# A change to a kernel

A Trainium2 kernel in raw Bass. Each change is traced through the code before it is run; then its result is given, and at the end why.

## The inputs

From the reference program:

~~~python
kernel_name = 'mk_conv_preact_d4_conv_nhwc256_0eda12'
~~~

The reference program's inputs, by name, type and shape:

~~~text
x: float32 [8, 32, 32, 256]
L0_conv_Wq: float32 [256, 256]
L0_conv_Wk: float32 [256, 256]
L0_conv_Wv: float32 [256, 256]
L0_conv_Wo: float32 [256, 256]
L0_conv_ln_g: float32 [32]
L0_conv_ln_b: float32 [32]
L1_conv_W_up: float32 [1024, 256]
L1_conv_conv_w: float32 [512, 1, 4]
L1_conv_conv_b: float32 [512]
L1_conv_Wq: float32 [128, 4, 4]
L1_conv_Wk: float32 [128, 4, 4]
L1_conv_Wv: float32 [128, 4, 4]
L1_conv_W_i: float32 [8, 1536]
L1_conv_b_i: float32 [8]
L1_conv_W_f: float32 [8, 1536]
L1_conv_b_f: float32 [8]
L1_conv_norm_w: float32 [512]
L1_conv_skip: float32 [512]
L1_conv_W_down: float32 [256, 512]
L2_conv_qkv_w: float32 [768, 256]
L2_conv_qkv_b: float32 [768]
L2_conv_proj_w: float32 [256, 256]
L2_conv_proj_b: float32 [256]
L2_conv_rpb: float32 [8, 13, 13]
L3_conv_w_qkv: float32 [768, 256]
L3_conv_w_qn: float32 [32]
L3_conv_w_kn: float32 [32]
L3_conv_w_wp: float32 [16, 256]
L3_conv_b_wp: float32 [16]
L3_conv_w_on: float32 [256]
L3_conv_w_out: float32 [256, 256]
~~~

## The kernel

This version passes the check below. Parts that the changes do not touch are left out, as marked.

~~~python
import concourse.bass as bass
from concourse import mybir
from contextlib import ExitStack
import numpy as np
F32 = mybir.dt.float32
BF16 = mybir.dt.bfloat16
ALU = mybir.AluOpType
ACT = mybir.ActivationFunctionType
AX = mybir.AxisListType
B, SIDE, C = 8, 32, 256
T = SIDE * SIDE
P = 128
NT = T // P
HALVES = C // P
ROWS = P // SIDE
NH = 8
HD = C // NH
BANK = 512
INNER = 512
DH = INNER // NH
IT = INNER // P
TAPS = 4
WIN = 7
NEG = -1.0e30
MASKW = (2 * (NT - 1) * ROWS + ROWS) * SIDE
class Layer:
    def __init__(self, nc, ctx, tag):
        self.nc, self.ctx, self.tag, self.sems = nc, ctx, tag, []
        self.ps = ctx.enter_context(nc.psum_tensor(tag + "_psum", [P, 8 * BANK], F32))
    def sb(self, name, shape, dt=F32):
        return self.ctx.enter_context(self.nc.sbuf_tensor(self.tag + "_" + name, shape, dt))
    def sem(self, name):
        s = self.ctx.enter_context(self.nc.semaphore(self.tag + "_" + name))
        self.sems.append(s)
        return s
    def barrier_and_clear(self):
        nums = sorted(s.num for s in self.sems)
        starts = [n for n in nums if n - 1 not in nums]
        ends = [n + 1 for n in nums if n + 1 not in nums]
        for first, end in zip(starts, ends):
            self.nc.all_engine_barrier(sems_to_clear=range(first, end))
class Chain:
    def __init__(self, sem):
        self.sem, self.n = sem, 0
    def restart(self):
        self.n = 0
# ... lines 47 to 68 left out
    by_row = np.repeat(1.0 / np.sqrt(line), HD, 0).reshape(HALVES, P, SIDE)
# ... lines 70 to 99 left out
    c["dist"] = np.tile(np.where(inside, np.sqrt(dr * dr + dc * dc), 0.0), (NH, 1)).astype(f)
    c["outside"] = np.tile(np.where(inside, 0.0, NEG), (1, STEP)).astype(f)
# ... lines 102 to 112 left out
    shape = (9, TILE, TILE, KEYS, KEYS)
# ... lines 114 to 119 left out
def groupnorm(nc, L, g, x_in, xn, bank, b, load=None):
# ... lines 121 to 123 left out
            def _(sp):
                sp.dma_start(x_in[:, :, :], load[b, :, :, :]).then_inc(g.loaded, 16)
# ... lines 126 to 153 left out
        def _(pe):
            pe.wait_ge(g.chan, 1)
            nc.tensor.matmul(bank[:, 0:2 * HALVES], g.group_mean[:, :],
                             g.mv[:, :, :].rearrange("p h k -> p (h k)"), start=True, stop=True).then_inc(g.group, 1)
        @block.scalar
        def _(act):
            act.wait_ge(g.var, 1)
            nc.scalar.activation(g.root[:, :], g.sq[:, :], ACT.Sqrt).then_inc(g.sd, 1)
class Norm:
    def __init__(self, L, v):
        self.v = v
        self.stats = L.sb("gn_stats", [P, HALVES, T // BANK, 6])
        self.mv = L.sb("gn_mean_var", [P, HALVES, 2])
        self.gm = L.sb("gn_group", [P, 2 * HALVES])
        self.sq = L.sb("gn_sq", [P, HALVES])
        self.root = L.sb("gn_root", [P, HALVES])
        self.rstd = L.sb("gn_rstd", [P, HALVES])
        self.shift = L.sb("gn_shift", [P, HALVES])
        self.group_mean = L.sb("gn_group_mean", [P, P])
        self.loaded = L.sem("gn_loaded")
        self.chan = L.sem("gn_channel_stats")
        self.group = L.sem("gn_group_stats")
        self.var = L.sem("gn_variance")
        self.sd = L.sem("gn_deviation")
def load_all(nc, L, pairs):
    done = L.sem("weights")
    with nc.Block() as block:
        @block.sync
        def _(sp):
            for n, (dst, src) in enumerate(pairs):
                if n % 2 == 0:
                    sp.dma_start(dst, src).then_inc(done, 16)
            sp.wait_ge(done, 16 * len(pairs))
        @block.scalar
        def _(act):
            for n, (dst, src) in enumerate(pairs):
                if n % 2 == 1:
                    act.dma_start(dst, src).then_inc(done, 16)
# ... lines 192 to 196 left out
    def __init__(self, L, parts=None):
        self.parts = parts if parts is not None else [L.sb(f"part{s}", [P, 2 * HALVES, T], BF16) for s in range(3)]
        self.q = L.sb("q_stack", [self.ROWS, self.SLOTS, 2, T], BF16)
        self.k = L.sb("k_stack", [self.ROWS, self.SLOTS, 2, T], BF16)
        self.part_ready = L.sem("part_ready")
        self.rest_ready = L.sem("rest_ready")
        self.loaded = [L.sem(f"stack_loaded{s}") for s in range(self.SLOTS)]
    def scalar(self, nc, act, qk, ready=None):
# ... lines 205 to 213 left out
    def vector(self, nc, dve, qk, halves=range(HALVES)):
# ... lines 215 to 247 left out
class Ring:
    def __init__(self, L, order, count, first, width):
        self.at = {name: n for n, name in enumerate(order)}
        self.ps, self.count, self.first, self.width = L.ps, count, first, width
        self.full = [L.sem(f"ring{s}_full") for s in range(count)]
        self.taken = [L.sem(f"ring{s}_taken") for s in range(count)]
# ... lines 254 to 266 left out
    def is_taken(self, eng, name):
        s, turn = self.where(name)
        eng.wait_ge(self.taken[s], turn + 1)
    def filled(self, name):
        return self.full[self.where(name)[0]]
    def took(self, name):
# ... lines 273 to 280 stand in the diff
        self.group_mean = sb("group_mean", [P, P])
        self.stats = sb("gn_stats", [P, HALVES, 2, 6])
        self.mv = sb("gn_mean_var", [P, HALVES, 2])
        self.sqm = sb("gn_mean2", [P, HALVES])
        self.gm = sb("gn_group", [P, HALVES, 2])
        self.negm = sb("gn_negmean", [P, HALVES])
        self.var = sb("gn_var", [P, HALVES])
        self.rstd = sb("gn_rstd", [P, HALVES])
# ... lines 289 to 292 left out
class Groups:
    def __init__(self, L, xT, shared, done):
        self.xT, self.done = xT, done
        self.group_mean, self.stats, self.mv, self.sqm = shared.group_mean, shared.stats, shared.mv, shared.sqm
        self.gm, self.negm, self.var, self.rstd = shared.gm, shared.negm, shared.var, shared.rstd
        self.loaded = [L.sem(f"x_loaded{s}") for s in range(len(xT))]
        self.measured, self.combined = L.sem("gn_stats_ready"), 0
        self.got_moments, self.got_var = L.sem("gn_measured"), L.sem("gn_var_ready")
        self.got_log, self.got_root = L.sem("gn_log_ready"), L.sem("gn_root_ready")
# ... lines 302 to 330 left out
        src = ring.region(("gn", b))[:, 0:2 * HALVES].rearrange("p (h k) -> p h k", k=2)
# ... lines 332 to 349 left out
TILE = 4
KEYS = TILE + WIN - 1
NKEY = KEYS * KEYS
BANDS = SIDE // TILE
STEP = 4
STEPS = T // TILE ** 2 // STEP
HALF_DECAY = 4 * MASKW
# ... lines 357 to 387 left out
def layer0(nc, A, x, y, added, shared):
    with ExitStack() as ctx:
        L = Layer(nc, ctx, "l0")
        PS = L.ps
        ring = Ring(L, layer0_order(), 3, 0, T)
        vstep, pstep = Chain(L.sem("vstep")), Chain(L.sem("pstep"))
        wq = L.sb("wq", [P, HALVES, C])
        wk = shared.view(HALF_DECAY, HALVES, C)
        wv = L.sb("wv", [P, HALVES, C])
        wo = L.sb("wo", [P, HALVES, C])
        table = L.sb("rot_table", [P, 2 * (2 * SIDE - 1)])
        row_scale = L.sb("row_scale", [P, HALVES, SIDE])
        decay = [shared.view(0, 4, MASKW), L.sb("decay", [P, 4, MASKW])]
        head_mean = L.sb("head_mean", [P, P])
        ln_g = L.sb("ln_g", [P, 1])
        ln_b = L.sb("ln_b", [P, 1])
        ones = L.sb("ones", [P, HD])
        wmean = L.sb("wv_mean", [P, HALVES, NH])
        xT = shared.x[0:2]
        norm = Groups(L, xT, shared, 0)
        res = [L.sb("res", [P, T]), shared.space[:, AFTER_WEIGHTS1:AFTER_WEIGHTS1 + T]]
        qk = L.sb("qk", [P, HALVES, 2, T])
        sw = L.sb("swapped", [P, 2, T])
# ... lines 411 to 419 left out
        xn_ready, sw_ready, rot_done = L.sem("xn_ready"), L.sem("sw_ready"), L.sem("rot_done")
        sized, weighed, summed = L.sem("sized"), L.sem("weighed"), L.sem("summed")
        o_copied, d_copied, den_ready = L.sem("o_copied"), L.sem("d_copied"), L.sem("den_ready")
        squared, log_ready, inv_ready, y_ready, g_ready = (L.sem(n) for n in (
# ... lines 424 to 449 stand in the diff
            t = table[:, k * (2 * SIDE - 1) + a * SIDE // 2:(k + 1) * (2 * SIDE - 1)]
            return bass.AP(t.tensor, t.offset, [t.ap[0], [1, SIDE // 2], [1, SIDE]])
# ... lines 452 to 467 left out
        with nc.Block() as block:
            @block.sync
            def _(sp):
# ... lines 471 to 476 stand in the diff
                load(1)
                for b in range(B + 1):
                    if 0 < b < B:
                        ring.is_full(sp, ("v", 2 * b - 1))
                        if b + 1 == B:
                            sp.wait_ge(stored, 16 * HALVES)
                        load(b + 1)
                    if b == B:
                        ring.is_taken(sp, ("s", (HALF_BATCHES - 1) * QUADS - 1, 1))
                        sp.dma_start(res[1], x[B - 1, :, 1, :]).then_inc(last_loaded, 16)
                        for dst, src in weights1(shared, A):
                            sp.dma_start(dst, src).then_inc(next_loaded, 16)
                    for m in range(HALVES if b > 0 else 0):
                        k = HALVES * (b - 1) + m
                        of = res[0][:, :] if k + 1 < HALVES * B else res[1]
                        if k + 1 < HALVES * B:
                            if k > 0:
                                sp.wait_ge(stored, 16 * k)
# ... lines 495 to 500 left out
            def _(pe):
# ... lines 502 to 565 left out
                def add_sizes(p):
# ... lines 567 to 573 left out
                    for N in tiles:
                        for a in range(4):
# ... lines 576 to 582 stand in the diff
                        N = H * QUADS + n
# ... lines 584 to 600 left out
            def _(dve):
# ... lines 602 to 606 left out
                def rotate(name):
# ... lines 608 to 614 stand in the diff
                        nc.vector.stream_shuffle(sw[:, U % 2, s], ring.region(name)[:, s], [p ^ 1 for p in range(32)]).then_inc(sw_ready, 1)
# ... lines 616 to 621 stand in the diff
                    for a in range(2):
                        half_full(name, a)
                        s = slice(a * BANK, (a + 1) * BANK)
                        i = nc.vector.scalar_tensor_tensor(D[:, g, s], D[:, g, s], 1e-5, ring.region(name)[:, s], ALU.mult, ALU.add)
# ... lines 626 to 643 left out
                def weight(H, n):
# ... lines 645 to 651 left out
                    for p in range(2):
                        name = ("s", N, p)
                        ring.is_full(dve, name)
                        nc.vector.tensor_tensor(probs[:, N % 2, 2 * p:2 * p + 2, :], ring.region(name).rearrange("p (a n) -> p a n", a=2),
# ... lines 656 to 663 stand in the diff
                        weight(H, n)
                        for name in layer0_fill(H, n):
                            if name[0] in ("q", "k"):
                                rotate(name)
# ... lines 668 to 682 left out
            def _(act):
# ... lines 684 to 725 left out
                def gelu(H):
                    act.wait_ge(y_ready, H + 1)
                    if H % HALVES == 0 and H > 0:
# ... lines 729 to 736 stand in the diff
# ... lines 737 to 763 left out
            def _(pool):
# ... lines 765 to 769 left out
                def rotate(name):
                    H = name[1]
                    U, g = 2 * H + (name[0] == "k"), H % HALVES
                    for a in range(2):
                        pool.wait_ge(sw_ready, 2 * U + a + 1)
                        s = slice(a * BANK, (a + 1) * BANK)
                        i = nc.gpsimd.tensor_tensor(by_row(sw[:, U % 2, s]), by_row(sw[:, U % 2, s]), turned(1, a), ALU.mult)
                    pstep(pool, i)
                    ring.is_taken(pool, name)
                    to = qk[:, g, U % 2, :]
                    i = nc.gpsimd.tensor_tensor(to, to, sw[:, U % 2, :], ALU.add)
                    if name[0] == "q":
                        pstep(pool, i)
                        i = nc.gpsimd.tensor_tensor(by_row(to), by_row(to), row_scale[:, g, :].unsqueeze(2).to_broadcast([P, SIDE, SIDE]),
                                                    ALU.mult)
                    i.then_inc(rot_done, 1)
# ... lines 786 to 790 left out
                def add_pair(p):
                    pool.wait_ge(sized, 2 * p + 2)
# ... lines 793 to 800 stand in the diff
# ... lines 801 to 806 left out
                        if n - 2 * g in (1, 3) and H + 1 < HALF_BATCHES:
                            rotate(("q" if n - 2 * g == 1 else "k", H + 1))
                        if g == 0 and n == 9:
# ... lines 810 to 824 stand in the diff
    return names
def layer1_steps():
    return [(u, t) for u in range(-2, UNITS + 1) for t in range(CHUNKS)]
# ... lines 828 to 837 left out
def layer1(nc, A, x, y, rows_c, rows_e, shared):
    with ExitStack() as ctx:
        L = Layer(nc, ctx, "l1")
        PS = L.ps
        ring = Ring(L, layer1_order(), 3, 0, T)
        vstep, astep, pstep = Chain(L.sem("vstep")), Chain(L.sem("astep")), Chain(L.sem("pstep"))
        wup, wdn, wv, back, gw, E, next_w = space1(shared)
        wq = L.sb("w_query", [P, IT, P])
# ... lines 846 to 860 left out
        wmean = L.sb("wv_mean", [P, IT, 2])
        ones = L.sb("ones", [P, BANK])
# ... lines 863 to 889 left out
        NV = CHUNKS * 2 * NH
        vals = L.sb("tok_vals", [P, 2, NV + IT * CHUNKS])
        norm = Groups(L, xT, shared, 1)
        xn_ready = L.sem("xn_ready")
        xm_ready, border_ready, conv_step, conv_done, xa_ready = (L.sem(n) for n in ("xm_ready", "border_ready", "conv_step", "conv_done", "xa_ready"))
        ln_ready, c_ready, args_ready = L.sem("ln_ready"), L.sem("c_ready"), L.sem("row_args_ready")
        small_ready, e_ready, m_ready = L.sem("small_ready"), L.sem("e_ready"), L.sem("m_ready")
        c_stored, e_stored = L.sem("c_stored"), L.sem("e_stored")
        c_loaded = [L.sem(f"c_loaded{s}") for s in range(3)]
# ... lines 899 to 903 left out
        res_loaded, stored = [L.sem(f"res_loaded{s}") for s in range(2)], [L.sem(f"stored{s}") for s in range(2)]
        folded, wq_ready, consts_ready = L.sem("folded"), L.sem("wq_ready"), L.sem("consts_ready")
        rest_loaded, next_loaded = L.sem("rest_loaded"), L.sem("next_loaded")
# ... lines 907 to 919 left out
        with nc.Block() as block:
# ... lines 921 to 1159 left out
            def _(dve):
# ... lines 1161 to 1302 left out
                for u, t in layer1_steps():
# ... lines 1304 to 1316 left out
                    if t == 2 and 0 <= f < UNITS:
                        scale(f)
                    if t == 3:
# ... lines 1320 to 1326 stand in the diff
                            residual(f)
# ... lines 1328 to 1332 left out
            def _(act):
# ... lines 1334 to 1430 left out
                for u, t in layer1_steps():
# ... lines 1432 to 1446 left out
                    if t == 2 and 0 <= n < UNITS:
# ... lines 1448 to 1454 stand in the diff
                            decay(N + 1)
# ... lines 1456 to 1459 left out
                    if t == 1 and u % 2 == 0 and u // 2 + 1 <= B:
                        if u >= 0:
                            norm.root(nc, act, u // 2 + 1)
                        if u == -2:
# ... lines 1464 to 1466 left out
                            act.wait_ge(consts_ready, 1)
            @block.gpsimd
            def _(pool):
                def mask(N):
                    pool.wait_ge(c_loaded[N % 3], 16 * (N // 3 + 1))
# ... lines 1472 to 1489 left out
                def border(n):
                    pool.wait_ge(xm_ready, 2 * n)
                    if n >= 2:
                        pool.wait_ge(conv_done, 4 * (n - 1))
                    nc.gpsimd.tensor_copy(xm[n % 2][:, :, 0:TAPS - 1], xm[(n - 1) % 2][:, :, BANK:]).then_inc(border_ready, 1)
# ... lines 1495 to 1502 left out
                for u, t in layer1_steps():
# ... lines 1504 to 1511 left out
                    if t == 1:
# ... lines 1513 to 1516 left out
                        if u == -2:
                            pool.wait_ge(consts_ready, 1)
# ... lines 1519 to 1529 stand in the diff
        self.keys = keys
        self.ident = L.sb("ident", [P, P])
        self.q = L.sb("q_blocks", [P, HALVES, T // 16, 32])
        self.logits = L.sb("logits", [P, 4, STEP, NKEY])
        self.low = L.sb("low", [P, 4, STEP])
        self.total = L.sb("total", [P, 4, STEP])
        self.inv = L.sb("inv", [P, 4, STEP])
        self.pt = L.sb("PT", [P, 2, BANK])
        self.v = L.sb("V_windows", [P, slots, STEP, C])
        self.s_ready, self.l_ready, self.e_ready = L.sem("s_ready"), L.sem("l_ready"), L.sem("e_ready")
        self.inv_ready, self.p_ready = L.sem("inv_ready"), L.sem("p_ready")
        self.turned, self.pt_ready, self.weighed = L.sem("turned"), L.sem("pt_ready"), L.sem("weighed")
        self.o_copied = L.sem("o_copied")
        self.v_stored = L.sem("v_stored")
        self.v_loaded = [L.sem(f"v_loaded{s}") for s in range(slots)]
# ... lines 1545 to 1554 left out
    def scores(self, nc, pe, N, add=None):
# ... lines 1556 to 1642 left out
def layer2_order():
    order = [("v", 0, j) for j in range(4)] + [("q", 0, 0, g) for g in range(HALVES)]
    order += [("k", 0, u) for u in range(4)]
    for b in range(B):
        for n in range(STEPS):
# ... lines 1648 to 1659 left out
                    order.append(("k", b + 1, n - 10))
# ... lines 1661 to 1667 stand in the diff
        ring = Ring(L, layer2_order(), 2, 6 * BANK, BANK)
        vstep, pstep = Chain(L.sem("vstep")), Chain(L.sem("pstep"))
        wqkv = space1(shared)[-1]
        wo = L.sb("w_proj", [P, HALVES, C])
# ... lines 1672 to 1675 left out
        pair = L.sb("pair", [P, 2])
# ... lines 1677 to 1679 left out
        keys = [L.sb(f"keys{s}", [P, HALVES, T]) for s in range(2)]
        vs = L.sb("V", [P, NT, C])
        OT = L.sb("OT", [P, HALVES, T])
        norm = Groups(L, xT, shared, 1)
# ... lines 1684 to 1689 stand in the diff
            def _(sp):
                def load(b):
                    sp.dma_start(norm.x(b)[:, :, :], x[b, :, :, :] if b < B else y[0, :, :, :]).then_inc(norm.loaded[b % 3], 16)
                def store_values(b, j):
                    ring.is_taken(sp, ("v", b, j))
                    dst = vimg[b % 2][j * 2 * P:(j + 1) * 2 * P, :].rearrange("(t p) c -> p t c", t=2)
                    sp.dma_start(dst, vs[:, 2 * j:2 * j + 2, :]).then_inc(w.v_stored, 16)
                def store(b, half):
# ... lines 1698 to 1700 left out
                    sp.dma_start(y[b, :, :, s], norm.x(b)[:, :, s]).then_inc(stored, 16)
                sp.dma_start(wo[:, :, :], A["L2_WprojT"].rearrange("(k p) n -> p k n", k=HALVES)).then_inc(rest_loaded, 16)
                sp.dma_start(bias[:, :, :].rearrange("p k n -> p (k n)"), A["L2_bias"]).then_inc(rest_loaded, 16)
                sp.dma_start(window[:, :, :].rearrange("p k n -> p (k n)"), A["window"]).then_inc(rest_loaded, 16)
                for b in (1, 2):
# ... lines 1706 to 1711 stand in the diff
                for N in range(w.slots - 3):
                    w.gather(sp, N)
                for b in range(B):
                    for n in range(STEPS):
                        if n == 5 and b > 0:
                            store(b - 1, 1)
# ... lines 1718 to 1723 stand in the diff
                        if M < B * STEPS:
                            if M % STEPS == 0:
                                sp.wait_ge(w.v_stored, 64 * (b + 2))
                            w.gather(sp, M)
# ... lines 1728 to 1734 stand in the diff
                    name = ("v", b, j)
# ... lines 1736 to 1803 left out
            def _(dve):
# ... lines 1805 to 1819 left out
                dve.wait_ge(rest_loaded, 112)
# ... lines 1821 to 1827 left out
                for N in range(B * STEPS + 2):
# ... lines 1829 to 1833 left out
                    if n == 0 and b < B:
                        norm.moments(nc, dve, vstep, b + 1)
                    if n == 1 and b < B:
# ... lines 1837 to 1842 stand in the diff
# ... lines 1843 to 1848 left out
            def _(act):
# ... lines 1850 to 1900 left out
            def _(pool):
                def apply(b, j):
                    norm.apply(nc, pool, xn, b, j % 2, slice(j // 2 * BANK, (j // 2 + 1) * BANK)).then_inc(xn_ready, 1)
                for N in range(B * STEPS + 1):
# ... lines 1905 to 1910 stand in the diff
                        if n == 2:
                            norm.is_rooted(pool, b + 1)
                            for g in range(HALVES):
                                ring.is_full(pool, ("q", b, 1, g))
# ... lines 1915 to 1923 stand in the diff
# ... lines 1924 to 1937 left out
def layer3_order():
    order = [unit_name(u, -1) for n in range(4, 11) for u in layer3_units(n) if u[0] != "out"]
    order += [("mean", 0, j) for j in range(8)]
    for b in range(B + 1):
        for n in range(STEPS):
# ... lines 1943 to 1951 left out
# ... lines 1952 to 1958 stand in the diff
        order = layer3_order()
        ring = Ring(L, order, 2, 6 * BANK, BANK)
        silu_at = {name: n for n, name in enumerate(name for name in order if name[0] in ("v", "k", "q", "out"))}
        silu_names = list(silu_at)
# ... lines 1963 to 1981 stand in the diff
        rec = L.sb("rec", [P, 4, BANK])
        vs = L.sb("V", [P, NT, C])
        VT = L.sb("VT", [P, 3, HALVES, BANK])
        OT = L.sb("OT", [P, HALVES, T])
        osq = L.sb("O_square", [P, HALVES, BANK])
        orec = L.sb("O_rec", [P, BANK])
        soft = shared.view(1664, SOFTS, STEP * NKEY)
        args = L.sb("args", [P, 2, T // 16])
        sharp = L.sb("sharp", [P, 2, T // 16])
        border = L.sb("border", [P, 2, T // 16])
        width = L.sb("width", [P, T // 16])
        norm = Groups(L, xT, shared, 1)
# ... lines 1994 to 1998 left out
# ... lines 1999 to 2006 stand in the diff
            @block.sync
            def _(sp):
                def load(b):
                    sp.dma_start(norm.x(b)[:, :, :], x[b, :, :, :]).then_inc(norm.loaded[b % 3], 16)
                def store_values(b, j):
                    ring.is_taken(sp, ("v", b, j))
                    for t in range(2):
                        row = 8 * j + 4 * t + WIN // 2
                        dst = bass.AP(vimg[b % 2].tensor, (row * IMAGE + WIN // 2) * C, [[IMAGE * C, 4], [1, SIDE * C]])
                        sp.dma_start(dst, vs[:, 2 * j + t, :]).then_inc(w.v_stored, 16)
# ... lines 2017 to 2024 left out
                def store(b, half):
                    sp.wait_ge(added, 4 * b + 2 * half + 2)
                    s = slice(half * BANK, (half + 1) * BANK)
                    sp.dma_start(out[b, :, :, s], norm.x(b)[:, :, s]).then_inc(stored, 16)
# ... lines 2029 to 2043 stand in the diff
                for N in range(w.slots - 3):
                    w.gather(sp, N)
                for b in range(B + 1):
                    for n in range(STEPS):
                        M = b * STEPS + n + w.slots - 3
# ... lines 2049 to 2064 left out
            def _(pe):
# ... lines 2066 to 2126 left out
                def out_mean(b, half):
# ... lines 2128 to 2130 left out
                    for g in range(HALVES):
                        i = nc.tensor.matmul(ring.region(name), all_mean[:, :], osq[:, g, :], start=(g == 0), stop=(g == 1))
                    i.then_inc(ring.filled(name), 1)
                for n in range(4, 11):
# ... lines 2135 to 2142 stand in the diff
                    b, n = step_of(N)
# ... lines 2144 to 2174 left out
            def _(dve):
# ... lines 2176 to 2229 left out
                def finish(b, half, g):
# ... lines 2231 to 2236 left out
                    nc.vector.tensor_tensor(OT[:, g, s], OT[:, g, s], VT[:, H % 3, g, :], ALU.add).then_inc(z_ready, 1)
                def scale_query(b, j):
# ... lines 2239 to 2243 left out
                    for a in range(2):
                        i = nc.vector.scalar_tensor_tensor(w.q[:, g, half * 32:(half + 1) * 32, a * 16:(a + 1) * 16],
                                                           sq_q[:, u, :].rearrange("p (t q) -> p t q", q=16), pair[:, a:a + 1],
                                                           rec[:, j % 4, :].rearrange("p (t q) -> p t q", q=16), ALU.mult, ALU.mult)
# ... lines 2248 to 2265 stand in the diff
                            silu(unit_name(u, -1))
# ... lines 2267 to 2269 left out
                for j in range(8):
                    if MEANS[j][0] == "k":
# ... lines 2272 to 2278 stand in the diff
                        for M in (N, N + 1):
                            dve.wait_ge(soft_ready, M + 1)
                            w.add_and_low(nc, dve, M, adds, GAIN)
# ... lines 2282 to 2310 left out
            def _(act):
# ... lines 2312 to 2371 left out
                def copy_out(b, half):
# ... lines 2373 to 2382 left out
                    for g in range(HALVES):
                        act.wait_ge(w.o_copied, 2 * H + g + 1)
                        nc.scalar.activation(osq[:, g, :], OT[:, g, s], ACT.Square).then_inc(o_squared, 1)
                def root_of_out(b, half):
# ... lines 2387 to 2390 left out
                        act.wait_ge(z_ready, 2 * H)
# ... lines 2392 to 2408 stand in the diff
                        if u[0] != "out":
# ... lines 2410 to 2464 left out
            def _(pool):
# ... lines 2466 to 2473 left out
                def soft_args(M):
                    if M >= SOFTS:
                        pool.wait_ge(w.l_ready, STEP * (M - SOFTS + 1))
# ... lines 2477 to 2482 left out
                def apply(b):
                    norm.is_rooted(pool, b)
                    if b > 0:
                        ring.is_full(pool, ("q", b - 1, 1, 1))
# ... lines 2487 to 2493 stand in the diff
                    b, n = step_of(N)
# ... lines 2495 to 2507 left out
        L.barrier_and_clear()
def build(nc, A):
    out = nc.dram_tensor("out", (B, P, HALVES, T), F32, kind="ExternalOutput").ap()
    rows_c, rows_e = ([nc.dram_tensor(f"{n}{s}", (NH, BANK), F32, kind="Internal").ap() for s in range(2)] for n in ("rows_c", "rows_e"))
    vimg2 = [nc.dram_tensor(f"v_image{s}", (T, C), F32, kind="Internal").ap() for s in range(2)]
    y0, y1, y2 = (nc.dram_tensor(n, (B, P, HALVES, T), F32, kind="Internal").ap() for n in ("y0", "y1", "y2"))
    added = [nc.semaphore(f"added{s}").__enter__() for s in range(3)]
    shared = Shared(nc)
# ... lines 2516 to 2524 stand in the diff
    from concourse import mybir as _mybir
# ... lines 2526 to 2566 left out
    turned = _np.arange(2 * NH) ^ 2
    arrays["L3_WwpT"] = _np.concatenate([_np.pad(i["L3_conv_w_wp"][o].T, ((0, 0), (0, 32 - 2 * NH))) for o in (slice(None), turned)], 1)
    arrays["L3_b_wp"] = _np.stack([_np.tile(_np.pad(i["L3_conv_b_wp"][o], (0, 32 - 2 * NH)), 4) for o in (slice(None), turned)], 1)
    arrays["L3_w_on"] = i["L3_conv_w_on"].reshape(HALVES, P).T
    arrays["L3_w_qk"] = _np.stack([_np.tile(i["L3_conv_w_qn"], P // HD), _np.tile(i["L3_conv_w_kn"], P // HD)], 1)
    arrays.update(shape_constants())
    arrays = {k: _np.ascontiguousarray(v) for k, v in arrays.items()}
    A = {k: nc.dram_tensor(k, v.shape, _mybir.dt.from_np(v.dtype), kind="ExternalInput").ap() for k, v in arrays.items()}
# ... lines 2575 to 2577 left out
~~~

## The check

Each version is built for the chip and then run in the instruction-level simulator with its race detector on. The run must end, and the outputs must be finite and agree with the reference within bounds. A version can fail by a data race, a semaphore race, a deadlock, NaN or inf, wrong values, a read of memory that it has not written, or a refusal by the build. The simulator fills memory that was never written with NaN and refuses most reads of bytes that still belong to an earlier tile. The race detector takes semaphore waits and drains, with what follows from them, as order. Queue order serves between TensorE's matmuls and transposes, except in the row-tile case below; on another engine it does not order a compute instruction's write after an earlier compute instruction's read, whatever the distance. It also counts as data races, when nothing orders them, two engines on one PSUM bank and 32-partition quadrant, reads included; two matmuls from different row tiles of one tiling mode into one bank and quadrant; and two Pool instructions in which different Q7 cores both read or both write the same 16 partitions, the cores being counted from each operand's start partition. A wait on an engine's compute instruction covers its earlier compute instructions. Most reads of SBUF or PSUM bytes last written under another tensor's name are refused, padding included.

## Change 1, to the kernel above

~~~diff
--- before.py
+++ after.py
@@ -273,8 +273,8 @@
         return self.taken[self.where(name)[0]]
 class Shared:
     def __init__(self, nc):
-        def sb(name, shape):
-            return nc.sbuf_tensor("shared_" + name, shape, F32).__enter__()
+        def sb(name, shape, dt=F32):
+            return nc.sbuf_tensor("shared_" + name, shape, dt).__enter__()
         self.new = sb
         self.x = [sb(f"x{s}", [P, HALVES, T]) for s in range(3)]
         self.space = sb("space", [P, 8192])
@@ -424,26 +424,9 @@
             "squared", "log_ready", "inv_ready", "y_ready", "g_ready"))
         res_loaded, last_loaded, stored = L.sem("res_loaded"), L.sem("last_loaded"), L.sem("stored")
         next_loaded = L.sem("next_loaded")
+        first_loaded, rest_loaded, wv_ready = L.sem("first_loaded"), L.sem("rest_loaded"), L.sem("wv_ready")
         def wview(w):
             return w.rearrange("(k p) n -> p k n", p=P)
-        load_all(nc, L, [
-            (wq[:, :, :], wview(A["L0_WqT"])), (wk[:, :, :], wview(A["L0_WkT"])),
-            (wv[:, :, :], wview(A["L0_WvT"])), (wo[:, :, :], wview(A["L0_WoT"])),
-            (norm.group_mean[:, :], A["group_mean"]), (head_mean[:, :], A["head_mean"]),
-            (table[:, :], A["rot_table"]), (row_scale[:, :, :].rearrange("p g r -> p (g r)"), A["row_scale"]),
-            (ln_g[:, :], A["L0_ln_g"]), (ln_b[:, :], A["L0_ln_b"]),
-        ])
-        with nc.Block() as block:
-            @block.vector
-            def _(dve):
-                nc.vector.memset(ones[:, :], 1.0)
-                heads = wv[:, :, :].rearrange("p k (h d) -> p k h d", d=HD)
-                vstep(dve, nc.vector.tensor_reduce(wmean[:, :, :], heads, axis=AX.X, op=ALU.add))
-                vstep(dve, nc.vector.tensor_scalar(wmean[:, :, :], wmean[:, :, :], 1.0 / HD, 0.0, ALU.mult, ALU.add))
-                vstep(dve, nc.vector.tensor_tensor(heads, heads, wmean[:, :, :].unsqueeze(3).to_broadcast([P, HALVES, NH, HD]),
-                                                   ALU.subtract))
-        L.barrier_and_clear()
-        vstep.restart()
         def by_row(ap):
             return ap.rearrange("p (r c) -> p r c", c=SIDE)
         def turned(k, a):
@@ -471,6 +454,9 @@
                 def load(b):
                     sp.dma_start(norm.x(b)[:, :, :], x[b, :, :, :] if b < B else y[0, :, :, :]).then_inc(norm.loaded[b % 2], 16)
                 load(0)
+                sp.dma_start(wq[:, :, :], wview(A["L0_WqT"])).then_inc(first_loaded, 16)
+                sp.dma_start(wv[:, :, :], wview(A["L0_WvT"])).then_inc(rest_loaded, 16)
+                sp.dma_start(table[:, :], A["rot_table"]).then_inc(rest_loaded, 16)
                 for g in range(HALVES):
                     sp.dma_start(decay[g][:, :, :].rearrange("p h n -> p (h n)"),
                                  A["decay"][:, 4 * g * MASKW:4 * (g + 1) * MASKW]).then_inc(decay_loaded[g], 16)
@@ -576,7 +562,10 @@
                             i = nc.tensor.matmul(PS[a * HD:(a + 1) * HD, 7 * BANK:8 * BANK], ones[:, :], sizes[:, slot(N), a, :],
                                                  start=(p % PAIRS == 0), stop=(p % PAIRS == PAIRS - 1 and N == tiles[-1]))
                     i.then_inc(summed, 1)
+                pe.wait_ge(first_loaded, 48)
                 for name in layer0_order()[0:4]:
+                    if name[0] == "v":
+                        pe.wait_ge(wv_ready, 1)
                     fill(name)
                 for H in range(HALF_BATCHES):
                     for n in range(QUADS):
@@ -608,7 +597,7 @@
                     H = name[1]
                     U = 2 * H + (name[0] == "k")
                     if U >= 2:
-                        dve.wait_ge(rot_done, U - 1)
+                        dve.wait_ge(rot_done, max(U - 1, 2))
                     for a in range(2):
                         half_full(name, a)
                         s = slice(a * BANK, (a + 1) * BANK)
@@ -616,6 +605,13 @@
                         i = nc.vector.tensor_tensor(by_row(qk[:, H % HALVES, U % 2, s]), by_row(ring.region(name)[:, s]),
                                                     turned(0, a), ALU.mult)
                     i.then_inc(ring.took(name), 1)
+                def finish_first_key():
+                    dve.wait_ge(sw_ready, 4)
+                    ring.is_taken(dve, ("k", 0))
+                    for a in range(2):
+                        s = slice(a * BANK, (a + 1) * BANK)
+                        vstep(dve, nc.vector.tensor_tensor(by_row(sw[:, 1, s]), by_row(sw[:, 1, s]), turned(1, a), ALU.mult))
+                    nc.vector.tensor_tensor(qk[:, 0, 1, :], qk[:, 0, 1, :], sw[:, 1, :], ALU.add).then_inc(rot_done, 1)
                 def variance(H):
                     name, g = ("var", H), H % HALVES
                     dve.wait_ge(den_ready, 2 * (H + 1))
@@ -656,8 +652,16 @@
                                                 decay[g][:, 2 * p:2 * p + 2, s0:s0 + BANK], ALU.mult).then_inc(ring.took(name), 1)
                 norm.moments(nc, dve, vstep, 0)
                 norm.collect(nc, dve, ring, 0)
+                nc.vector.memset(ones[:, :], 1.0)
+                dve.wait_ge(rest_loaded, 112)
+                heads = wv[:, :, :].rearrange("p k (h d) -> p k h d", d=HD)
+                vstep(dve, nc.vector.tensor_reduce(wmean[:, :, :], heads, axis=AX.X, op=ALU.add))
+                vstep(dve, nc.vector.tensor_scalar(wmean[:, :, :], wmean[:, :, :], 1.0 / HD, 0.0, ALU.mult, ALU.add))
+                nc.vector.tensor_tensor(heads, heads, wmean[:, :, :].unsqueeze(3).to_broadcast([P, HALVES, NH, HD]),
+                                        ALU.subtract).then_inc(wv_ready, 1)
                 rotate(("q", 0))
                 rotate(("k", 0))
+                finish_first_key()
                 for H in range(HALF_BATCHES):
                     b, g = H // HALVES, H % HALVES
                     for n in range(QUADS):
@@ -729,8 +733,15 @@
                         ring.is_full(act, ("out", H // HALVES - 1, 1))
                     to = O[:, 1, :] if H % HALVES else g0[:, :]
                     nc.scalar.activation(to, O[:, H % HALVES, :], ACT.Gelu, bias=ln_b[:, :], scale=ln_g[:, :]).then_inc(g_ready, 1)
+                for dst, src, done in ((norm.group_mean[:, :], A["group_mean"], first_loaded), (wk, wview(A["L0_WkT"]), first_loaded),
+                                       (wo[:, :, :], wview(A["L0_WoT"]), rest_loaded),
+                                       (row_scale[:, :, :].rearrange("p g r -> p (g r)"), A["row_scale"], rest_loaded),
+                                       (ln_g[:, :], A["L0_ln_g"], rest_loaded), (ln_b[:, :], A["L0_ln_b"], rest_loaded),
+                                       (head_mean[:, :], A["head_mean"], rest_loaded)):
+                    act.dma_start(dst, src).then_inc(done, 16)
                 nc.scalar.preload_act_table_set(LN_SET)
                 norm.root(nc, act, 0)
+                act.wait_ge(rest_loaded, 112)
                 values(0)
                 for H in range(HALF_BATCHES):
                     b, g = H // HALVES, H % HALVES
@@ -793,8 +804,8 @@
                     nc.gpsimd.dma_start(sizes[:, slot(2 * p), :, :], sizes[:, slot(2 * p + 1), :, :],
                                         accum_op=ALU.add).then_inc(added[p % 3], 16)
                 apply(0)
+                pool.wait_ge(rest_loaded, 112)
                 rotate(("q", 0))
-                rotate(("k", 0))
                 for H in range(HALF_BATCHES):
                     b, g = H // HALVES, H % HALVES
                     for n in range(QUADS):
@@ -810,15 +821,20 @@
                             apply(b + 1)
                 denominator(2 * HALF_BATCHES - 1)
         L.barrier_and_clear()
+IMAGE = SIDE + 2 * (WIN // 2)
+GAIN = 10000.0 / 2
 UNITS = 2 * B
 CHUNKS = BANK // P
 LAST = UNITS * CHUNKS
 D2 = DH + 2
 ROOT_EPS = 1e-5 ** 0.5
+def layer1_ups(u):
+    return (0, 1) if u == -2 else (u + 2,) if 0 <= u < UNITS - 2 else ()
 def layer1_fill(u, t):
-    p, n, f = u + 2, u + 1, u - 1
+    n, f = u + 1, u - 1
+    ups = [("up", k, m) for k in layer1_ups(u) for m in range(2)]
     names = {0: [("z", f, 0), ("z", f, 1), ("g", n)], 1: [("fi", n), ("q", n, 0), ("q", n, 1)], 2: [("r", f, 0), ("r", f, 1), ("tok", n)],
-             3: [("up", p, 0), ("up", p, 1), ("down", f)]}[t]
+             3: ups + [("down", f)]}[t]
     names = [name for name in names if 0 <= name[1] < UNITS]
     if t == 0 and u % 2 == 0 and 0 < u // 2 + 1 <= B:
         names.append(("gn", u // 2 + 1))
@@ -1320,7 +1336,7 @@
                         if 0 <= f < UNITS:
                             skip(f)
                             gate(f)
-                        if 0 <= p < UNITS:
+                        for p in layer1_ups(u):
                             conv_steps = convolve(p, 0, conv_steps)
                             conv_steps = convolve(p, 1, conv_steps)
                         if 0 <= f < UNITS:
@@ -1448,7 +1464,7 @@
                         token_values(n)
                         row_exps(n)
                     if t == 3:
-                        if 0 <= p < UNITS:
+                        for p in layer1_ups(u):
                             up(p, 0)
                             up(p, 1)
                         if 0 <= N + 1 < LAST:
@@ -1519,11 +1535,27 @@
                     if t == 2 and 0 <= n < UNITS:
                         mask(N + 2)
                     if t == 3:
-                        if p % 2 and 0 <= p < UNITS:
-                            border(p)
+                        for p in layer1_ups(u):
+                            if p % 2:
+                                border(p)
                         if 0 <= n < UNITS:
                             mask(N + 2)
         L.barrier_and_clear()
+class Constants3:
+    def __init__(self, shared):
+        def sb(name, shape, dt=F32):
+            return shared.new("l3_" + name, shape, dt)
+        self.b_wp, self.pair, self.w_on, self.w_qk = sb("b_wp", [P, 2]), sb("pair", [P, 2]), sb("w_on", [P, HALVES]), sb("w_qk", [P, 2])
+        self.head_mean, self.all_mean, self.dist = sb("head_mean", [P, P]), sb("all_mean", [P, P]), sb("dist", [P, NKEY])
+        self.outside, self.pick = sb("outside", [P, STEP * NKEY], BF16), sb("pick", [P, 32], BF16)
+        self.eps4 = sb("eps4", [P, 1])
+        self.keys = [sb(f"keys{s}", [P, HALVES, IMAGE * IMAGE]) for s in range(2)]
+        self.raw_outside = shared.space[:, 1664:1664 + STEP * NKEY]
+        self.raw_pick = shared.space[:, 1664 + STEP * NKEY:1664 + STEP * NKEY + 32]
+    def loads(self, A):
+        return [(self.b_wp[:, :], A["L3_b_wp"]), (self.pair[:, :], A["pair"]), (self.w_on[:, :], A["L3_w_on"]),
+                (self.w_qk[:, :], A["L3_w_qk"]), (self.head_mean[:, :], A["head_mean"]), (self.dist[:, :], A["dist"]),
+                (self.raw_outside[0:16, :], A["outside"]), (self.raw_outside[64:80, :], A["outside"]), (self.raw_pick, A["pick"])]
 class Tiles:
     def __init__(self, L, keys, side, vimg, slots):
         self.ps, self.side, self.vimg, self.slots = L.ps, side, vimg, slots
@@ -1661,7 +1693,7 @@
             if n >= 14:
                 order.append(("out", b, 0, n - 14))
     return order + [("out", B - 1, 1, 0), ("out", B - 1, 1, 1)]
-def layer2(nc, A, x, y, vimg, shared, x_other):
+def layer2(nc, A, x, y, vimg, shared, x_other, c3, vimg3):
     with ExitStack() as ctx:
         L = Layer(nc, ctx, "l2")
         PS = L.ps
@@ -1684,6 +1716,7 @@
         w = Tiles(L, keys, SIDE, vimg, 8)
         xn_ready = L.sem("xn_ready")
         stored = L.sem("stored")
+        c_loaded, keys_cleared, c_ready = L.sem("c_loaded"), L.sem("keys_cleared"), L.sem("c_ready")
         rest_loaded, next_loaded, bias_ready = (L.sem(n) for n in ("rest_loaded", "next_loaded", "bias_ready"))
         with nc.Block() as block:
             @block.sync
@@ -1706,6 +1739,8 @@
                     load(b)
                 for dst, n in zip(space2(shared), ("L3_WqkvT", "L3_WwpT")):
                     sp.dma_start(dst, A[n].rearrange("(k p) n -> p k n", k=HALVES)).then_inc(next_loaded, 16)
+                for dst, src in c3.loads(A):
+                    sp.dma_start(dst, src).then_inc(c_loaded, 16)
                 for j in range(4):
                     store_values(0, j)
                 sp.wait_ge(w.v_stored, 64)
@@ -1718,6 +1753,12 @@
                             if b + 2 <= B:
                                 sp.wait_ge(stored, 32 * b)
                                 load(b + 2)
+                        if (b, n) == (1, 9):
+                            sp.wait_ge(keys_cleared, 1)
+                            for s in range(2):
+                                zeros = c3.keys[1][:, :, :].rearrange("p g n -> p (g n)")
+                                dst = vimg3[s].rearrange("n c -> (n c)").rearrange("(p n) -> p n", p=P)
+                                sp.dma_start(dst, zeros).then_inc(next_loaded, 16)
                         if 5 <= n < 9 and b + 1 < B:
                             store_values(b + 1, n - 5)
                         M = b * STEPS + n + w.slots - 3
@@ -1728,7 +1769,7 @@
                     store(b, 0)
                 store(B - 1, 1)
                 sp.wait_ge(stored, 32 * B)
-                sp.wait_ge(next_loaded, 32)
+                sp.wait_ge(next_loaded, 64)
             @block.tensor
             def _(pe):
                 def values(b, j):
@@ -1837,6 +1878,15 @@
                         norm.collect(nc, dve, ring, b + 1)
                     if n in (3, 4) and 0 < b < B:
                         residual(b - 1, 1, n - 3)
+                    if (b, n) == (1, 8):
+                        dve.wait_ge(c_loaded, 16 * len(c3.loads(A)))
+                        dve.wait_ge(c_ready, 1)
+                        for r in range(2):
+                            rows = slice(64 * r, 64 * r + 16)
+                            nc.vector.tensor_copy(c3.outside[rows, :], c3.raw_outside[rows, :])
+                        nc.vector.tensor_copy(c3.pick[:, :], c3.raw_pick)
+                        nc.vector.scalar_tensor_tensor(c3.w_qk[:, 0:1], c3.w_qk[:, 0:1], HD ** -0.5 / GAIN, c3.w_qk[:, 1:2], ALU.mult,
+                                                       ALU.mult)
                     if 10 <= n < 14 and b + 1 < B:
                         to_image(b + 1, n - 10)
                     if n >= 14 and b < B:
@@ -1905,6 +1955,14 @@
                     b, n = N // STEPS, N % STEPS
                     if N > 0:
                         w.scale(nc, pool, N - 1)
+                    if (b, n) == (1, 6):
+                        nc.gpsimd.memset(c3.outside[:, :], 0.0)
+                        nc.gpsimd.memset(c3.eps4[:, :], 4e-6)
+                        nc.gpsimd.memset(c3.all_mean[:, :], 1.0 / C).then_inc(c_ready, 1)
+                    if b == 1 and n in (7, 8):
+                        i = nc.gpsimd.memset(c3.keys[8 - n][:, :, :], 0.0)
+                        if n == 7:
+                            i.then_inc(keys_cleared, 1)
                     if b < B:
                         if n == 1:
                             norm.variance(nc, pool, pstep, ring, b + 1)
@@ -1915,9 +1973,7 @@
                         if 2 <= n < 6:
                             apply(b + 1, n - 2)
         L.barrier_and_clear()
-IMAGE = SIDE + 2 * (WIN // 2)
 SOFTS = 10
-GAIN = 10000.0 / 2
 MAXD = float(np.sqrt(2.0) * (WIN // 2))
 SOFT_PLAN = {4: (6, 8), 5: (8, 11), 6: (11, 13), 7: (13, 15), 8: (15, 17), 9: (17, 20), 10: (20, 22)}
 def layer3_units(n):
@@ -1952,7 +2008,7 @@
             if n == 11 and b < B:
                 order.append(("om", b, 0))
     return order
-def layer3(nc, A, x, out, vimg, shared, x_other):
+def layer3(nc, A, x, out, vimg, shared, x_other, c3):
     with ExitStack() as ctx:
         L = Layer(nc, ctx, "l3")
         PS = L.ps
@@ -1963,19 +2019,11 @@
         vstep, astep, pstep = Chain(L.sem("vstep")), Chain(L.sem("astep")), Chain(L.sem("pstep"))
         wqkv, wwp = space2(shared)
         wo = L.sb("w_out", [P, HALVES, C])
-        b_wp = L.sb("b_wp", [P, 2])
-        pair = L.sb("pair", [P, 2])
-        w_on = L.sb("w_on", [P, HALVES])
-        w_qk = L.sb("w_qk", [P, 2])
-        head_mean = L.sb("head_mean", [P, P])
-        all_mean = L.sb("all_mean", [P, P])
-        dist = L.sb("dist", [P, NKEY])
-        outside = L.sb("outside", [P, STEP * NKEY], BF16)
-        pick = L.sb("pick", [P, 32], BF16)
-        eps4 = L.sb("eps4", [P, 1])
+        b_wp, pair, w_on, w_qk, eps4 = c3.b_wp, c3.pair, c3.w_on, c3.w_qk, c3.eps4
+        head_mean, all_mean, dist, outside, pick = c3.head_mean, c3.all_mean, c3.dist, c3.outside, c3.pick
         xT = [x_other, shared.x[2], shared.x[1]]
         xn = shared.x[0]
-        keys = [L.sb(f"keys{s}", [P, HALVES, IMAGE * IMAGE]) for s in range(2)]
+        keys = c3.keys
         sq_q = shared.view(1664 + SOFTS * STEP * NKEY, 4, BANK)
         tanh = L.sb("tanh", [P, 2, BANK])
         square = L.sb("square", [P, 3, BANK])
@@ -1999,8 +2047,8 @@
         wp_tanh, wp_mult, wp_ready, wp_loaded, wp_used = (L.sem(n) for n in ("wp_tanh", "wp_mult", "wp_ready", "wp_loaded", "wp_used"))
         arg_ready, soft_ready = L.sem("arg_ready"), L.sem("soft_ready")
         o_squared, or_ready, z_ready, added = L.sem("o_squared"), L.sem("or_ready"), L.sem("z_ready"), L.sem("added")
-        stored, cleared = L.sem("stored"), L.sem("cleared")
-        rest_loaded, keys_cleared, consts_ready = L.sem("rest_loaded"), L.sem("keys_cleared"), L.sem("consts_ready")
+        stored = L.sem("stored")
+        rest_loaded = L.sem("rest_loaded")
         def step_of(n):
             return n // STEPS, n % STEPS
         with nc.Block() as block:
@@ -2029,15 +2077,10 @@
                 def in_halves(w):
                     return w.rearrange("(k p) n -> p k n", k=HALVES)
                 sp.dma_start(wo[:, :, :], in_halves(A["L3_WoutT"])).then_inc(rest_loaded, 16)
-                sp.wait_ge(keys_cleared, 1)
-                for s in range(2):
-                    zeros = keys[1][:, :, :].rearrange("p g n -> p (g n)")
-                    sp.dma_start(vimg[s].rearrange("n c -> (n c)").rearrange("(p n) -> p n", p=P), zeros).then_inc(cleared, 16)
                 for b in (1, 2):
                     load(b)
                 for half in range(2):
                     spread_args(0, half)
-                sp.wait_ge(cleared, 32)
                 for j in range(4):
                     store_values(0, j)
                 sp.wait_ge(w.v_stored, 128)
@@ -2135,8 +2178,7 @@
                     for u in layer3_units(n):
                         if u[0] != "out":
                             unit(unit_name(u, -1))
-                pe.wait_ge(rest_loaded, 176)
-                pe.wait_ge(consts_ready, 1)
+                pe.wait_ge(rest_loaded, 32)
                 for j in range(8):
                     mean(0, j)
                 for N in range(B * STEPS + 10):
@@ -2248,18 +2290,6 @@
                     i.then_inc(q_done, 1)
                 def adds(N, i):
                     return soft[:, N % SOFTS, i * NKEY:(i + 1) * NKEY]
-                nc.vector.memset(keys[1][:, :, :], 0.0).then_inc(keys_cleared, 1)
-                nc.vector.memset(eps4[:, :], 4e-6)
-                nc.vector.memset(all_mean[:, :], 1.0 / C)
-                nc.vector.memset(keys[0][:, :, :], 0.0)
-                vstep(dve, nc.vector.memset(outside[:, :], 0.0))
-                dve.wait_ge(rest_loaded, 176)
-                for r in range(2):
-                    nc.vector.tensor_copy(outside[64 * r:64 * r + 16, :], soft[64 * r:64 * r + 16, 0, :])
-                nc.vector.tensor_copy(pick[:, :], osq[:, 0, 0:32])
-                nc.vector.scalar_tensor_tensor(w_qk[:, 0:1], w_qk[:, 0:1], HD ** -0.5 / GAIN, w_qk[:, 1:2], ALU.mult,
-                                               ALU.mult).then_inc(consts_ready, 1)
-                dve.wait_ge(consts_ready, 1)
                 for n in range(4, 11):
                     for u in layer3_units(n):
                         if u[0] != "out":
@@ -2272,7 +2302,6 @@
                         scale_key(0, number_of(j))
                     else:
                         scale_query(0, j)
-                dve.wait_ge(cleared, 32)
                 for N in range(B * STEPS + 10):
                     b, n = step_of(N)
                     if b < B and n % 2 == 0:
@@ -2392,17 +2421,7 @@
                     nc.scalar.activation(orec[:, :], ring.region(name), ACT.Ln, bias=eps4[:, :]).then_inc(ring.took(name), 1)
                     ring.is_taken(act, name)
                     nc.scalar.activation(orec[:, :], orec[:, :], ACT.Exp, scale=-0.5).then_inc(or_ready, 1)
-                act.dma_start(b_wp[:, :], A["L3_b_wp"]).then_inc(rest_loaded, 16)
-                for r in range(2):
-                    act.dma_start(soft[64 * r:64 * r + 16, 0, :], A["outside"]).then_inc(rest_loaded, 16)
-                act.dma_start(osq[:, 0, 0:32], A["pick"]).then_inc(rest_loaded, 16)
-                act.dma_start(pair[:, :], A["pair"]).then_inc(rest_loaded, 16)
-                act.dma_start(w_qk[:, :], A["L3_w_qk"]).then_inc(rest_loaded, 16)
-                act.dma_start(dist[:, :], A["dist"]).then_inc(rest_loaded, 16)
-                act.dma_start(head_mean[:, :], A["head_mean"]).then_inc(rest_loaded, 16)
                 act.dma_start(w.ident[:, :], A["ident"]).then_inc(rest_loaded, 16)
-                act.dma_start(w_on[:, :], A["L3_w_on"]).then_inc(rest_loaded, 16)
-                act.wait_ge(consts_ready, 1)
                 nc.scalar.preload_act_table_set("exp_and_others")
                 for n in range(4, 11):
                     for u in layer3_units(n):
@@ -2487,7 +2506,6 @@
                     for j in range(4):
                         norm.apply(nc, pool, xn, b, j % 2, slice(j // 2 * BANK, (j // 2 + 1) * BANK)).then_inc(xn_ready, 1)
                 affine(0)
-                pool.wait_ge(consts_ready, 1)
                 for M in range(6):
                     soft_args(M)
                 for N in range(B * STEPS + 1):
@@ -2516,9 +2534,10 @@
     layer0(nc, A, A["x"], y0, added, shared)
     layer1(nc, A, y0, y1, rows_c, rows_e, shared)
     x_other = shared.new("x3", [P, HALVES, T])
-    layer2(nc, A, y1, y2, vimg2, shared, x_other)
+    c3 = Constants3(shared)
     vimg3 = [nc.dram_tensor(f"v_padded{s}", (IMAGE * IMAGE, C), F32, kind="Internal").ap() for s in range(2)]
-    layer3(nc, A, y2, out, vimg3, shared, x_other)
+    layer2(nc, A, y1, y2, vimg2, shared, x_other, c3, vimg3)
+    layer3(nc, A, y2, out, vimg3, shared, x_other, c3)
 def kernel(**inputs):
     import numpy as _np
     import concourse.bacc as _bacc
~~~

### Trace

1. Hunks in order.
- `Shared.sb` gains a dtype.
- Layer 0: `load_all`, the `wv` centring block and its barrier go; new semaphores `first_loaded`, `rest_loaded`, `wv_ready`.
- SP loads `wq`, `wv`, `table` before `decay`.
- PE waits `first_loaded` 48, and `wv_ready` before "v" names.
- DVE `rotate` waits `max(U - 1, 2)`; new `finish_first_key` on `sw`, `qk`, `rot_done`.
- DVE main gets `memset(ones)` and the centring.
- ACT issues seven DMAs and waits `rest_loaded` 112.
- Pool waits 112 and drops `rotate(("k", 0))`.
- Layer 1: `layer1_ups` alters `layer1_fill` and the DVE, ACT and Pool loops.
- `Constants3`: persistent SBUF, with `raw_outside` and `raw_pick` as views of `shared.space`.
- Layer 2: `c_loaded`, `keys_cleared`, `c_ready`; SP loads the constants and zeroes `vimg3`; final wait 64; DVE copies; Pool memsets.
- Layer 3: constants come from `c3`; `cleared`, `keys_cleared` and `consts_ready` go; PE waits 32.
- `build` passes `c3` and `vimg3`.

2. Layer 0 load counts. `first_loaded`: `wq`, `group_mean`, `wk` give 3 × 16 = 48. `rest_loaded`: `wv` and `table` from SP, plus `wo`, `row_scale`, `ln_g`, `ln_b` and `head_mean` from ACT, give 7 × 16 = 112. Every wait is for the full sum, so no partial count meets it.

3. Readers of those loads. DVE waits 112 before `wv` and `table`. Pool waits 112 before `table` and `row_scale`. ACT waits 112 before `ln_g` and `ln_b`. PE reads `wq`, `wk` and `group_mean` after 48. For `wo` and `head_mean` PE has no direct wait. `wv_ready` follows DVE's 112 wait, and PE waits on it if a "v" name is among `layer0_order()[0:4]`. That order is left out, but ACT's `values(0)` ahead of the loop points to one. If none were there, PE's later waits on rotated `qk` would still follow the 112 waits, though `wv` itself would then depend on those. `memset(ones)` precedes the `wv_ready` instruction, so a wait on that covers it.

4. Deadlock at the start? DVE runs `norm.collect` before its 112 wait. That needs PE's "gn" fill, which needs 48 from DMAs that SP and ACT issue before any wait. If "v" came before "q" in the ring, `wv_ready` would still come before DVE's `rotate`. ACT's `norm.root` precedes its own 112 wait. No printed cycle exists.

5. `wk` is `shared.view(HALF_DECAY, ...)` and `decay[0]` is `shared.view(0, 4, MASKW)`. MASKW = (2·7·4+4)·32 = 1920, so HALF_DECAY = 7680, exactly the end of `decay[0]`, and the two loads are disjoint. 7680 + 512 = 8192 fills `space`. `wk` is passed to the DMA as a bare view, which `res[1]` already is in a printed DMA.

6. `rot_done`. Pool's q0 rotation and DVE's `finish_first_key` each add 1, in either order. A wait for 1 could therefore be met by either increment. The DVE wait at U=2 was 1 and is now `max(1, 2)` = 2. U=3 waits 2 and U=4 waits 3. Could increment 3 overtake? Pool's U=2 rotation waits `sw_ready` 5, which DVE raises only after waiting `rot_done` 2, so both early increments are in by then. At U=31 the wait is 30, unchanged. PE's waits on `rot_done` are left out; scores need both q and k.

7. `finish_first_key` hazards on DVE. `sw_ready` 4 covers both shuffles into `sw[:, 1]`. `ring.is_taken(dve, ("k", 0))` covers the writes to `qk[:, 0, 1]`. `vstep` orders each multiply before the add. The later shuffle into `sw[:, 1]` at U=3 is a write after this read, and it follows a wait for 2, which includes this add. Pool works meanwhile on `sw[:, 0]` and `qk[:, 0, 0]`, which are other bytes. A key needs no `row_scale`, matching Pool's code.

8. Layer 1. Before: u=-2 made unit 0 and u=-1 made unit 1. Now u=-2 makes units 0 and 1, u=-1 makes none, and u=0..13 make units 2..15. The DVE, ACT and Pool loops all use `layer1_ups`. The PE loop lies in lines 921 to 1159, left out; whether it follows `layer1_fill` cannot be read. The DVE order is convolve 0 then convolve 1. `border(1)` waits `xm_ready` 2, raised by `up(0, ·)`, and writes `xm[1]` columns 0..2 from the tail of `xm[0]`. Does unit 1 need `xn` made at u=-1? Units 0 and 1 are the two 512-column halves of batch 0; the `apply` placement at lines 1504 to 1516 is left out. With three ring slots, four "up" names in a row need ACT to take each one, and it does so in the same order. At u=-2, `act.wait_ge(consts_ready, 1)` comes at t=1, earlier than these.

9. Space. `Constants3` is allocated after layer 1 and adds to layer 2. `keys` takes 2 × 2 × 1444 × 4 = 23104 B; the rest is 512 + 512 + 400 + 800 + 64 B and small vectors, about 25.5 KB. Printed layer 2 usage: shared x 24 KiB, `space` 32, `x3` 8, `wo` 2, `keys` 16, `V` 8, `OT` 8, `q_blocks` 16, `logits` 6.3, `PT` 4, `V_windows` 8·4·256·4 = 32, about 157 KiB. With the addition it is about 182 KiB plus the unseen `bias` and `window`. The Trainium skill, "SBUF — State Buffer", gives about 208 KiB usable. The total cannot be formed; roughly 26 KiB remain for the unseen tensors.

10. `raw_outside` covers columns 1664..2063 and `raw_pick` covers 2064..2095 of `space`. Does layer 2 use them? `wqkv` is `space1(shared)[-1]` and `space2` is being loaded, each 2·768 = 1536 columns, plus `wwp` at 2·64 = 128. 1536 + 128 = 1664, so `space2` ends where the raw views begin, in agreement with layer 3's `soft` at 1664. The offset of `wqkv` is left out. Layer 1 used these columns before its barrier.

11. Layer 2 constants. Nine DMAs give 144, and DVE waits 16 × 9. `c_ready` rides on the third Pool memset and covers the first two, so `outside` is zeroed before DVE's copies. The copies start at partitions 0 and 64, fp32 to bf16, and read only the loaded rows. The Pool memsets are full-height and start at partition 0, so each core keeps its own partitions. The `w_qk` update is unsignalled, but the layer barrier follows it.

12. Zeroing `vimg3`. At n=7 the memset target is `keys[8 - 7]` = `keys[1]`, which raises `keys_cleared`; n=8 clears `keys[0]`. Sizes: 1444·256/128 = 2888 = 2·1444 per partition. Can SP's wait at (1, 9) block Pool from reaching N=23? SP has by then issued gathers through M = 16+8+5 = 29, and Pool needs only step 22. `next_loaded` totals 2 + 2 DMAs = 64, and SP waits for all of them, so `keys[1]` is free before layer 3.

13. Layer 3. `rest_loaded` now has `wo` and `ident`, 32. The removed waits were on `cleared`, `keys_cleared` and `consts_ready`, replaced by layer 2's waits on `keys_cleared` and `next_loaded` and by its barrier. The ACT and Pool waits removed were on `consts_ready` only. Was `ident` or `wo` covered for PE? Yes, by the wait for 32. `soft` and `osq` lose their staging writes; their printed writers remain.

14. Weighing. No printed line shows a certain fault. The riskiest new access is the shared `rot_done` and `sw` hand-over in layer 0, closed by `dve.wait_ge(rot_done, max(U - 1, 2))`. Remaining risks lie in unseen lines: layer 2's SBUF total, the layer 1 PE order, and PE's `rot_done` waits. The forecast is a pass.

Verdict before the run: it passes the check (chance of passing: 66 in 100).

### Result

The version passed the check. It also gave the right result on a Trainium2 chip.

## Why change 1 passed

A near version failed with a data race:

~~~text
RaceCondition: Single-core race (core 0)
READ(l0_swapped) without proper synchronization with prior op WRITE(l0_swapped) which is DVE instruction #19, but this READ is only synchronized with DVE instructions through #13.
Prior Instruction I-4646 : DVE StreamShuffle wait:S[l0_half_filled]>=2 out=[dt.float32@l0_swapped_set+1024:[[2048, 128], [1, 512]]] in=[dt.float32@l0_psum_set+2048:[[4096, 128], [1, 512]]] mask=(1, 0, 3, 2, 5, 4, 7, 6, 9, 8, 11, 10, 13, 12, 15, 14, 17, 16, 19, 18, 21, 20, 23, 22, 25, 24, 27, 26, 29, 28, 31, 30)  update:S[l0_sw_ready]++1
[cut]
~~~

From that version to this one:

~~~diff
--- before.py
+++ after.py
@@ -607,4 +607,6 @@
                     i.then_inc(ring.took(name), 1)
                 def finish_first_key():
+                    dve.wait_ge(sw_ready, 4)
+                    ring.is_taken(dve, ("k", 0))
                     for a in range(2):
                         s = slice(a * BANK, (a + 1) * BANK)
~~~

The easiest place to break is `finish_first_key`, where DVE takes over the first key's rotation from Pool and reads `sw[:, 1, s]` soon after its own `stream_shuffle` wrote it. The rule comes from the Trainium skill, "VectorE: DVE Perf Modes": the pipeline flush between two DVE instructions does not make a same-engine read-after-write safe; a semaphore does.

`dve.wait_ge(sw_ready, 4)` supplies it. Each rotation adds 2, so q0 gives 1 and 2, k0 gives 3 and 4, and 4 is the shuffle of the second half. Pool had the same protection in the earlier kernel through `pool.wait_ge(sw_ready, 2 * U + a + 1)`.

The near version lacked this wait. Its message names I-4646, a StreamShuffle into `l0_swapped` at +1024 with 512 columns in rows of 2048, which is `sw[:, 1, 0:512]`. The message is cut before the reader, which is likely the first multiply of `finish_first_key`.

The second added line, `ring.is_taken(dve, ("k", 0))`, waits on the multiply that writes the second half of `qk[:, 0, 1, :]` before the add reads it. That multiply follows both shuffles on DVE, so this wait covers them too, and the run does not tell the two lines apart. A version lacking only that line: not run. The near version on a chip: not run.

The trace in hindsight. Step 13's list of removed waits leaves out `dve.wait_ge(rest_loaded, 176)`. Step 7 decided it: it named both waits that the near version lacked, and the count 4 is right. Step 14 named the right hand-over on `sw` but gave `max(U - 1, 2)` as the closing line; that line guards the later shuffle, while the run points to the two waits at the head of `finish_first_key`. Steps 3, 6, 8, 9 and 10 rested in part on left-out lines. The result settles those doubts for the check: layer 2 fits in SBUF, layer 1's PE order agrees with `layer1_ups`, PE's `rot_done` waits raise no semaphore race, and the raw views at 1664 clash with nothing live.

To carry over. When a step moves from one engine to the engine that produced its inputs, check that the semaphore waits moved with it: on DVE a read of what an earlier DVE instruction just wrote still needs a wait that covers that writer (on it or on a later DVE compute instruction, directly or through another engine that waited for it), or an explicit drain.
